# A change to a kernel

A Trainium2 kernel in raw Bass. Each change is traced through the code before it is run; then its result is given, and at the end why.

## The inputs

From the reference program:

~~~python
kernel_name = 'mk_decoder_postln_d2_seqx_r8_72f971'
~~~

The reference program's inputs, by name, type and shape:

~~~text
x: float32 [8, 256, 128]
ctx_1024: float32 [8, 256, 128]
L0_attn_wq: float32 [128, 128]
L0_attn_wk: float32 [128, 128]
L0_attn_wv: float32 [128, 128]
L0_attn_wo: float32 [128, 128]
L0_attn_Aq: float32 [128, 8]
L0_attn_Bq: float32 [8, 128]
L0_attn_Av: float32 [128, 8]
L0_attn_Bv: float32 [8, 128]
L0_xattn_W_Q: float32 [128, 128]
L0_xattn_b_Q: float32 [128]
L0_xattn_W_K: float32 [128, 128]
L0_xattn_b_K: float32 [128]
L0_xattn_W_V: float32 [128, 128]
L0_xattn_b_V: float32 [128]
L0_xattn_W_O: float32 [128, 128]
L0_xattn_b_O: float32 [128]
L0_ffn_weight_q: int8 [128, 128]
L0_ffn_weight_scale: float32 [128]
L0_ffn_bias: float32 [128]
L1_attn_Wq: float32 [128, 128]
L1_attn_Wk: float32 [128, 128]
L1_attn_Wv: float32 [128, 128]
L1_attn_Wb: float32 [128, 4]
L1_attn_conv_q_w: float32 [128, 4]
L1_attn_conv_k_w: float32 [128, 4]
L1_attn_conv_v_w: float32 [128, 4]
L1_attn_fir_short_w: float32 [4, 32, 5]
L1_attn_fir_long_w: float32 [4, 32, 64]
L1_attn_mlp_w1: float32 [144, 128]
L1_attn_mlp_b1: float32 [128]
L1_attn_mlp_w2: float32 [128, 4]
L1_attn_mlp_b2: float32 [4]
L1_attn_log_temp: float32 [4, 1]
L1_attn_o_norm_w: float32 [32]
L1_attn_Wo: float32 [128, 128]
L1_xattn_Wq: float32 [128, 128]
L1_xattn_bq: float32 [128]
L1_xattn_Wk: float32 [128, 128]
L1_xattn_bk: float32 [128]
L1_xattn_Wv: float32 [128, 128]
L1_xattn_bv: float32 [128]
L1_xattn_Wo: float32 [128, 128]
L1_xattn_bo: float32 [128]
L1_ffn_Wg: float32 [128, 16]
L1_ffn_bg: float32 [16]
L1_ffn_bias: float32 [16]
L1_ffn_W1: float32 [16, 128, 256]
L1_ffn_b1: float32 [16, 256]
L1_ffn_W2: float32 [16, 256, 128]
L1_ffn_b2: float32 [16, 128]
~~~

## The kernel

This version passes the check below. Parts that the changes do not touch are left out, as marked.

~~~python
from contextlib import ExitStack
import concourse.bass as bass
import numpy as np
from concourse import mybir
F32 = mybir.dt.float32
BF16 = mybir.dt.bfloat16
I32 = mybir.dt.int32
ACT = mybir.ActivationFunctionType
ALU = mybir.AluOpType
AX = mybir.AxisListType
P = 128
B, S = 8, 256
GB = 2
G = B // GB
T = GB * S
NT = T // P
# ... lines 17 to 63 left out
PER = {}
# ... lines 65 to 81 left out
def decoder(nc, A, out):
    ctx = ExitStack()
    with ctx:
        def sb(name, shape, dt=F32, life=None):
            return (life or ctx).enter_context(nc.sbuf_tensor(name, shape, dt))
        sems = {}
        def sem(name):
            name = STEPS[name][0] if name in STEPS else name
            if name not in sems:
                sems[name] = ctx.enter_context(nc.semaphore("s_" + name.replace(".", "_")))
            return sems[name]
        def at(name, i, n):
            if name not in STEPS:
                return sem(name), i.value(PER[name], n)
            kind, earlier = STEPS[name]
            return sem(name), i.value(PER[kind], n + earlier + BEFORE.get(kind, 0))
        def stage(kind, prefix, counts):
            for signal, n in counts.items():
                shared = f"{kind}.{signal}"
                STEPS[f"{prefix}.{signal}"] = (shared, PER.get(shared, 0))
                STAGE[f"{prefix}.{signal}"] = n
                PER[shared] = PER.get(shared, 0) + n
        bkA = ctx.enter_context(nc.psum_tensor("bkA", [P, 2, 512], F32))
        bkB = ctx.enter_context(nc.psum_tensor("bkB", [P, 2, 2, 512], F32))
        bkC = ctx.enter_context(nc.psum_tensor("bkC", [P, 512], F32))
        bkD = ctx.enter_context(nc.psum_tensor("bkD", [P, 512], F32))
# ... lines 108 to 122 left out
        ident = w("ident")
# ... lines 124 to 146 left out
        lnv = sb("lnv", [P, NT])
        r0 = sb("r0", [P, NT])
# ... lines 149 to 153 left out
        xs = sb("xs", [P, NT])
# ... lines 155 to 286 left out
        def attention_dve(dve, p, i, rope, causal, bias):
            def rc(name):
                return w(name).rearrange("p (o s) -> p o s", o=1).to_broadcast([P, GB, S])
            for n in range(2):
                bank = bkA if n == 0 else bkB[:, 0]
                if rope:
# ... lines 293 to 296 left out
                    nc.vector.tensor_tensor(v3(rt[:, 1, :]), v3(bank[:, 1, :]), rc("rope_s"), ALU.mult).then_inc(sem(f"{p}.rot"), 1)
# ... lines 298 to 300 left out
                else:
                    dve.wait_ge(*at(f"{p}.proj", i, n + 1))
                    b = w(f"{p}_bq" if n == 0 else f"{p}_bk")
                    nc.vector.tensor_scalar(qf[:, n, :], bank[:, 0, :], b, None, ALU.add).then_inc(sem(f"{p}.rot"), 1)
# ... lines 305 to 313 left out
            def max_parts(b):
# ... lines 315 to 320 left out
                nc.vector.tensor_tensor(mr[:, 0], m, mx16[:, :, :, 0:8], ALU.subtract).then_inc(s, 1)
# ... lines 322 to 324 left out
                nc.vector.tensor_tensor(mr[:, 1], mr[:, 0], mx16[:, :, :, 8:16], ALU.subtract).then_inc(s, 1)
# ... lines 326 to 361 left out
        def attention_act(act, p, i, rope, causal):
            s1, s2 = sem(f"{p}.p1"), sem(f"{p}.p2")
            for n in range(2):
                act.wait_ge(*at(f"{p}.rot", i, (3 if rope else 1) * (n + 1)))
                nc.scalar.copy(part[:, n, 0, :], qf[:, n, :]).then_inc(s1, 1)
            act.wait_ge(*at(f"{p}.proj", i, STAGE[f"{p}.proj"]))
            nc.scalar.copy(vaug[:, :, :, 0:DH],
                           bkB[:, 1, 0, :].rearrange("k (t h d) -> k t h d", t=NT, h=H)).then_inc(sem(f"{p}.v"), 1)
            for n in range(2):
                act.wait_ge(*at(f"{p}.res", i, n + 1))
                nc.scalar.copy(part[:, n, 1, :], resid[:, n, :]).then_inc(s2, 1)
            pairs = H // 2
            for b in range(GB):
# ... lines 375 to 377 left out
                nc.scalar.mul(nmT[:, :, :].rearrange("c t q -> c (t q)"), bkA16[:, 0:S], -1.0).then_inc(sem(f"{p}.nmT"), 1)
                for j in range(pairs):
# ... lines 380 to 384 left out
                    nc.scalar.activation(pT[:, n % 2, 0:wd], bkB[:, n % 2, :, :].rearrange("k t c -> k (t c)")[:, 0:wd],
                                         ACT.Exp, scale=SCALE).then_inc(sem(f"{p}.exp"), 1)
            act.wait_ge(*at(f"{p}.oT_ps", i, 1))
            nc.scalar.copy(oT[:, :], bkD[:, :]).then_inc(sem(f"{p}.oT"), 1)
        def attention_pool(pool, p, i, rope, causal):
            for n in range(2):
                pool.wait_ge(*at(f"{p}.p1", i, n + 1))
                nc.gpsimd.tensor_tensor(resid[:, n, :], qf[:, n, :], part[:, n, 0, :], ALU.subtract).then_inc(sem(f"{p}.res"), 1)
            for n in range(2):
                pool.wait_ge(*at(f"{p}.p2", i, n + 1))
                pool.wait_ge(*at(f"{p}.res", i, n + 1))
                nc.gpsimd.tensor_tensor(part[:, n, 2, :], resid[:, n, :], part[:, n, 1, :], ALU.subtract).then_inc(sem(f"{p}.p3"), 1)
# ... lines 397 to 410 left out
        def norm_dve(dve, p, i, y_ready):
# ... lines 412 to 417 left out
            nc.vector.tensor_tensor(bdif[:, :], bst[:, :, 1], bst[:, :, 4], ALU.subtract).then_inc(s, 1)
# ... lines 419 to 424 left out
            dve.wait_ge(*at(f"{p}.r0", i, 1))
            s = sem(f"{p}.newton")
            nc.vector.scalar_tensor_tensor(out=ra[:, :], in0=var[:, :], scalar=LN_EPS, in1=r0[:, :], op0=ALU.add, op1=ALU.mult).then_inc(s, 1)
            dve.wait_ge(*at(f"{p}.newton", i, 1))
            nc.vector.tensor_tensor(rb[:, :], ra[:, :], r0[:, :], ALU.mult).then_inc(s, 1)
            dve.wait_ge(*at(f"{p}.newton", i, 2))
            nc.vector.tensor_scalar(ra[:, :], rb[:, :], -0.5, 1.5, ALU.mult, ALU.add).then_inc(s, 1)
            dve.wait_ge(*at(f"{p}.newton", i, 3))
            nc.vector.tensor_tensor(rstd[:, :], ra[:, :], r0[:, :], ALU.mult).then_inc(s, 1)
            dve.wait_ge(*at(f"{p}.newton", i, 4))
            for t in range(NT):
                nc.vector.tensor_scalar(xg[:, t, :], y[:, t, :], mean[:, t:t + 1], rstd[:, t:t + 1], ALU.subtract, ALU.mult).then_inc(sem(f"{p}.x"), 1)
        def norm_act(act, p, i, dst):
            act.wait_ge(*at(f"{p}.mv", i, 6))
            nc.scalar.activation(lnv[:, :], var[:, :], ACT.Ln, bias=eps_ln[:, :]).then_inc(sem(f"{p}.lnv"), 1)
            act.wait_ge(*at(f"{p}.lnv", i, 1))
            nc.scalar.activation(r0[:, :], lnv[:, :], ACT.Exp, scale=-0.5).then_inc(sem(f"{p}.r0"), 1)
            if dst is not None:
                act.wait_ge(*at(f"{p}.xT_ps", i, 1))
                nc.scalar.copy(dst, bkA[:, 1, :].rearrange("c (b s) -> c b s", b=GB)).then_inc(sem(f"{p}.xT"), 1)
# ... lines 445 to 452 left out
        def ffn_dve(dve, i):
# ... lines 454 to 456 left out
            nc.vector.tensor_scalar(xs[:, :], am[:, :], 1e-6, 1.0 / 127.0, ALU.max, ALU.mult).then_inc(sem("F.xs"), 1)
            dve.wait_ge(*at("F.xs", i, 1))
            nc.vector.reciprocal(rxs[:, :], xs[:, :]).then_inc(sem("F.rxs"), 1)
# ... lines 460 to 465 left out
            nc.vector.tensor_scalar(xq16[:, :, :], xq[:, :, :], MAGIC, None, ALU.subtract).then_inc(sem("F.xq"), 1)
# ... lines 467 to 473 left out
        def ffn_pool(pool, i):
            pool.wait_ge(*at("n1.x", i, NT))
            pool.wait_ge(*at("F.xq", i, 1))
            nc.gpsimd.tensor_tensor(xq[:, :, :], xg[:, :, :],
                                    w("ffn_b").rearrange("p (o c) -> p o c", o=1).to_broadcast([P, NT, P]),
                                    ALU.add).then_inc(sem("F.xb"), 1)
        def ffn_pe(pe, i):
# ... lines 481 to 485 left out
            for t in range(NT):
                mm = nc.tensor.matmul(bkA[:, 0, t * P:(t + 1) * P], xqT[:, t * P:(t + 1) * P], ffn_w16[:, :], start=True, stop=True)
            mm.then_inc(sem("F.acc"), 1)
        def ffn_act(act, i):
            act.wait_ge(*at("F.xqT_ps", i, 1))
            nc.scalar.copy(xqT[:, :], bkD16[:, 0:T]).then_inc(sem("F.xqT"), 1)
        TAPS, SHORT, LONG = 4, 5, 64
        NH, DV, BLK = 4, 32, 32
        LEVELS = 5
        NU = P // BLK
        first = ExitStack()
        xTp = sb("xTp", [P, GB, TAPS - 1 + S], life=first)
        conv_bc = sb("conv_bc", [P, TAPS, 3 * P], life=first)
        Wqkv = sb("Wqkv", [P, 3 * P], life=first)
        DW = sb("DW", [P, DCOLS], life=first)
        qkv = sb("qkv", [P, NT, 3 * P], life=first)
        sq = sb("sq", [P, NT, 2 * NH, DV], life=first)
# ... lines 503 to 531 stand in the diff
            pe.wait_ge(*at("n2.xT", i, 1))
            for t in range(NT):
                c = TAPS - 1 + (t % 2) * P
                mm = nc.tensor.matmul(bkD[:, t * NH:(t + 1) * NH], xTp[:, t // 2, c:c + P], dw("Wb"), start=True, stop=True)
            mm.then_inc(sem("D.z"), 1)
            for t in range(NT):
                for j in range(TAPS):
                    c = j + (t % 2) * P
                    mm = nc.tensor.matmul(bkB[:, t // 2, t % 2, 0:3 * P], xTp[:, t // 2, c:c + P], conv_bc[:, j, :],
                                          start=j == 0, stop=j == TAPS - 1)
            mm.then_inc(sem("D.qkv"), 1)
            pe.wait_ge(*at("D.silu", i, 1))
# ... lines 544 to 629 stand in the diff
                                    (sh_tm[:, :, :], sh_d, at("D.shc", i, 1)),
                                    (d_tm[:, :, :, :].rearrange("p b s c -> p (b s) c"), dl_d, at("D.oc", i, 2))):
                sp.wait_ge(*ready)
                sp.dma_start(dst[:, tiles, :], src).then_inc(sem("free"), 16)
        def delta_act(act, i):
            act.wait_ge(*at("D.z", i, 1))
            nc.scalar.activation(ez[:, :], bkD[:, 0:NT * NH], ACT.Exp, scale=-1.0).then_inc(sem("D.ez"), 1)
            act.wait_ge(*at("D.qkv", i, 1))
            nc.scalar.activation(qkv[:, :, :].rearrange("p (a b) c -> p a b c", a=2), bkB[:, :, :, 0:3 * P], ACT.Silu).then_inc(sem("D.silu"), 1)
# ... lines 639 to 680 stand in the diff
            dve.wait_ge(*at("D.ez", i, 1))
            nc.vector.tensor_scalar(eb[:, :], ez[:, :], 1.0, None, ALU.add).then_inc(sem("D.beta"), 1)
            dve.wait_ge(*at("D.beta", i, 1))
# ... lines 684 to 690 stand in the diff
            nc.vector.tensor_tensor(rsb[:, :], rsa[:, :], rs0[:, :], ALU.mult).then_inc(s, 1)
            dve.wait_ge(*at("D.newton", i, 2))
            nc.vector.tensor_scalar(rsa[:, :], rsb[:, :], -0.5, 1.5, ALU.mult, ALU.add).then_inc(s, 1)
            dve.wait_ge(*at("D.newton", i, 3))
            nc.vector.tensor_tensor(rn[:, :], rsa[:, :], rs0[:, :], ALU.mult).then_inc(s, 1)
            dve.wait_ge(*at("D.newton", i, 4))
# ... lines 697 to 748 stand in the diff
        c_view = A["ctx"].rearrange("(n p) c -> p n c", p=P)
        out_view = out.rearrange("(n p) c -> p n c", p=P)
        @block.sync
        def _(sp):
            for n in range(4):
                sp.dma_start(DW[32 * n:32 * n + 32, :], A["DW"][32 * n:32 * n + 32, :]).then_inc(sem("free"), 16)
            sp.dma_start(lora[:, :], A["lora"]).then_inc(s_lora, 16)
            sp.dma_start(rows[:, :], A["rows"]).then_inc(s_rows, 16)
            sp.dma_start(W[:, :], A["W"]).then_inc(s_w, 16)
            sp.dma_start(conv_bc[:, :, :], A["conv"]).then_inc(sem("load_DW"), 16)
            sp.dma_start(Wqkv[:, :], A["Wqkv"]).then_inc(sem("load_DW"), 16)
            sp.dma_start(ffn_wi[:, :], A["ffn_w"]).then_inc(s_wi, 16)
            i = Turn(sp, "first")
# ... lines 762 to 771 left out
        def _(pool):
            nc.gpsimd.memset(vaug[:, :, :, 0:DH], 0.0).then_inc(s_memset, 1)
            nc.gpsimd.memset(vaug[:, :, :, DH:DH + 1], 1.0).then_inc(s_memset, 1)
            nc.gpsimd.memset(vaug[:, :, :, DH + 1:], 0.0).then_inc(s_memset, 1)
            nc.gpsimd.memset(mx16[:, :, :, :], 0.0).then_inc(s_memset, 1)
            nc.gpsimd.memset(eps_ln[:, :], LN_EPS).then_inc(s_memset, 1)
            nc.gpsimd.memset(xTp[:, :, :], 0.0).then_inc(s_memset, 1)
# ... lines 779 to 784 stand in the diff
                attention_pool(pool, "L0", i, True, True)
                attention_pool(pool, "X0", i, False, False)
                ffn_pool(pool, i)
                delta_pool(pool, k, i)
                i.next()
        @block.vector
        def _(dve):
            dve.wait_ge(s_w, 16)
            nc.vector.tensor_copy(ident16[:, :], ident).then_inc(s_const, 1)
            for n, name in enumerate(("mask_qk", "mask_kq")):
                nc.vector.tensor_copy(mask16[:, n, :, :], w(name).rearrange("p (o c) -> p o c", o=1).to_broadcast([P, 2, P])).then_inc(s_const, 1)
            nc.vector.tensor_copy(sel16[:, :, :], w("sel").rearrange("p (g k) -> p g k", g=HG)).then_inc(s_const, 1)
            dve.wait_ge(s_wi, 16)
            nc.vector.tensor_copy(ffn_w16[:, :], ffn_wi[:, :]).then_inc(s_const, 1)
            dve.wait_ge(s_lora_mm, 1)
            for n, name in enumerate(("L0_q", "L0_qs", "L0_v")):
                nc.vector.scalar_tensor_tensor(out=w(name), in0=bkA[:, 0, n * P:(n + 1) * P], scalar=LORA_SCALE,
                                               in1=w(name), op0=ALU.mult, op1=ALU.add).then_inc(s_lora_w, 1)
# ... lines 803 to 809 stand in the diff
                attention_dve(dve, "L0", i, True, True, False)
                norm_dve(dve, "n0", i, at("L0.y", i, 1))
                attention_dve(dve, "X0", i, False, False, True)
                norm_dve(dve, "n1", i, at("X0.y", i, 1))
                ffn_dve(dve, i)
                norm_dve(dve, "n2", i, at("F.y", i, 1))
                delta_dve(dve, k, i)
# ... lines 817 to 823 stand in the diff
                nc.scalar.copy(xT[:, :], bkA[:, 0, :]).then_inc(sem("xgT"), 1)
                nc.scalar.copy(cT[:, :], bkA[:, 1, :]).then_inc(sem("cgT"), 1)
                attention_act(act, "L0", i, True, True)
                norm_act(act, "n0", i, xT[:, :].rearrange("c (b s) -> c b s", b=GB))
# ... lines 828 to 834 left out
        def _(pe):
            pe.wait_ge(s_lora, 16)
            for n, a in enumerate((0, 0, 1)):
                mm = nc.tensor.matmul(bkA[:, 0, n * P:(n + 1) * P], lora[:, a * P:(a + 1) * P],
                                      lora[:, (2 + n) * P:(3 + n) * P], start=True, stop=True)
# ... lines 840 to 846 stand in the diff
            with pe.Fori(0, G) as k:
                pe.wait_ge(*at("xg", i, 16))
                pe.wait_ge(*at("cg", i, 16))
                for t in range(NT):
                    nc.tensor.transpose(bkA[:, 0, t * P:(t + 1) * P], xg[:, t, :], ident)
                for t in range(NT):
                    mm = nc.tensor.transpose(bkA[:, 1, t * P:(t + 1) * P], cg[:, t, :], ident)
# ... lines 854 to 861 left out
        first.close()
# ... lines 863 to 865 left out
        Tz = sb("Tz", [P, 2, FC, TW], life=filt)
        V2 = sb("V2", [P, G * NT, P], life=filt)
        Vc = sb("Vc", [P, 2, G * NT, FH], life=filt)
        Vp = sb("Vp", [P, 2, G * NT, FH], life=filt)
        LL = sb("LL", [G * NT, P, P], life=filt)
        ll_d = nc.dram_tensor("long_scratch", [B * S, P], F32, kind="Internal").ap().rearrange("(n p) c -> p n c", p=P)
# ... lines 872 to 910 left out
        def _(dve):
# ... lines 912 to 920 left out
            def results(k, u):
                dve.wait_ge(*at("L.fir", i, u + 1))
                nc.vector.tensor_scalar(LL[:, :, bass.ds(k * 2 * FC + u * FH, FH)],
                                        bkB[0:G * NT, u % 2, :, :].rearrange("n a (c j) -> n j (a c)", j=P), 1.0, None, ALU.mult).then_inc(sem("L.ll"), 1)
# ... lines 925 to 990 left out
        heads = lambda a: a.rearrange("p t (h d) -> p (t h) d", d=DV)
# ... lines 992 to 996 left out
        def newton(dve, name, i, var, eps, r0_, a_, b_, out_):
# ... lines 998 to 1006 left out
        def gate_dve(dve, i):
# ... lines 1008 to 1011 left out
            nc.vector.tensor_scalar(gmean[:, :], gs1[:, :], 1.0 / DV, None, ALU.mult).then_inc(sem("G.mean"), 1)
            nc.vector.tensor_reduce(gsa[:, :], x4, AX.X, ALU.add, apply_absolute_value=True).then_inc(sem("G.abs"), 1)
            nc.vector.tensor_scalar(stat(0), tsh(gs1), 1.0 / DV, None, ALU.mult).then_inc(sem("G.st"), 1)
# ... lines 1015 to 1017 left out
            nc.vector.tensor_scalar(stat(2), tsh(gsa), 1.0 / DV, None, ALU.mult).then_inc(sem("G.st"), 1)
            dve.wait_ge(*at("G.xsq", i, 1))
            nc.vector.tensor_reduce(gss[:, :], xc[:, :, :, :].rearrange("p t s (h d) -> p (t s h) d", d=DV), AX.X, ALU.add).then_inc(sem("G.ssq"), 1)
            dve.wait_ge(*at("G.ssq", i, 1))
            dve.wait_ge(*at("G.q", i, 1))
            nc.vector.tensor_scalar(stat(1), tsh(gss), 1.0 / DV, None, ALU.mult).then_inc(sem("G.st"), 1)
# ... lines 1024 to 1026 left out
            dve.wait_ge(*at("G.r0", i, 1))
# ... lines 1028 to 1034 left out
            nc.vector.tensor_tensor(f3(la), bkC[:, 0:NS].rearrange("p (t m) -> p t m", t=NT), hb(mw("b2")), ALU.add).then_inc(s, 1)
# ... lines 1036 to 1040 left out
            nc.vector.tensor_tensor(lc[:, :, :], lb[:, :, :], col(lm[:, :]).to_broadcast([P, NT * NH, 4]), ALU.subtract).then_inc(s, 1)
# ... lines 1042 to 1046 left out
            nc.vector.tensor_tensor(la[:, :, :], le[:, :, :], col(lrec[:, :]).to_broadcast([P, NT * NH, 4]), ALU.mult).then_inc(s, 1)
# ... lines 1048 to 1137 left out
            nc.vector.tensor_tensor(rlg[:, :, :], rt0[:, :, :], rb(mw("bias")), ALU.add).then_inc(s, 1)
# ... lines 1139 to 1179 left out
        def experts_act(act, i):
            act.wait_ge(*at("M.rt", i, 4 + NT))
            nc.scalar.activation(red[:, :], rd[:, :], ACT.Exp).then_inc(sem("M.ed"), 1)
            def relu(e):
                for f in range(HID):
# ... lines 1185 to 1187 left out
                    nc.scalar.activation(hr[:, e % 2, f, :], bkB[:, e % 2, f, :], ACT.Relu,
                                         bias=mw("eb1")[:, 2 * e + f:2 * e + f + 1]).then_inc(sem("M.relu"), 1)
# ... lines 1190 to 1199 left out
        def experts_pe(pe, i):
# ... lines 1201 to 1215 left out
            def down(e):
                pe.wait_ge(*at("M.h", i, e + 1))
                for f in range(HID):
                    c = MAT["W2"][0] + (e * HID + f) * P
                    mm = nc.tensor.matmul(bkC[:, :], MW[:, c:c + P], hT[:, e % 2, f, :], start=False, stop=e == NE - 1 and f == HID - 1,
                                          skip_group_check=True)
# ... lines 1222 to 1365 left out
def _layout2(inputs):
    f = lambda n: np.asarray(inputs[n])
    D = np.zeros((P, DCOLS), np.float32)
# ... lines 1369 to 1379 left out
    short = np.zeros((P, 5, P), np.float32)
    for k in range(5):
        short[np.arange(P), k, np.arange(P)] = f("L1_attn_fir_short_w").reshape(P, 5)[:, k]
    put("short", short.reshape(P, -1))
    conv = np.concatenate([f("L1_attn_conv_q_w"), f("L1_attn_conv_k_w"), f("L1_attn_conv_v_w")]).T
    M = np.zeros((P, MCOLS), np.float32)
# ... lines 1386 to 1422 left out
~~~

## The check

Each version is built for the chip and then run in the instruction-level simulator with its race detector on. The run must end, and the outputs must be finite and agree with the reference within bounds. A version can fail by a data race, a semaphore race, a deadlock, NaN or inf, wrong values, a read of memory that it has not written, or a refusal by the build. The simulator fills memory that was never written with NaN and refuses most reads of bytes that still belong to an earlier tile.

## Change 1, to the kernel above

~~~diff
--- before.py
+++ after.py
@@ -503,29 +503,35 @@
         ez, eb, beta = (sb(n, [P, NT * NH], life=first) for n in ("ez", "eb", "beta"))
         ss, lss, rs0, rsa, rsb, rn = (sb(n, [P, NT * 2 * NH], life=first) for n in ("ss", "lss", "rs0", "rsa", "rsb", "rn"))
         qkn = sb("qkn", [P, NT, 2 * NH, DV], life=first)
-        vb = sb("vb", [P, NT, NH, DV], life=first)
-        kb = sb("kb", [P, NT, NH, DV], life=first)
-        kT = sb("kT", [P, NT, 3 * P], life=first)
+        vkb = sb("vkb", [P, NT, 2, NH, DV], life=first)
+        vb, kb = vkb[:, :, 0], vkb[:, :, 1]
+        kT = sb("kT", [P, NT, 2 * P], life=first)
+        kz = sb("kz", [P, 2, NH, P], life=first)
         MT = sb("MT", [P, NT, NH, 2 * P], life=first)
         Cm = sb("Cm", [P, 2, NT * NH, P], life=first)
         LT = sb("LT", [P, NT * NH, P], life=first)
         TTf = sb("TTf", [P, NT * NH, P], life=first)
         Tc, TcT, Xs = (sb(n, [P, NT * NH, BLK], life=first) for n in ("Tc", "TcT", "Xs"))
-        rr = sb("rr", [P, GB, NH, DV], life=first)
-        uu = sb("uu", [P, GB, NH, DV], life=first)
-        wv = sb("wv", [P, GB, NH, DV], life=first)
+        zb = qkv[:, :, 0:2 * P].rearrange("p t (a h d) -> p t a h d", a=2, h=NH)
+        uz = sq[:, :, :, :].rearrange("p t (a h) d -> p t a h d", a=2)
+        u1 = sb("u1", [P, GB, NH, DV], life=first)
+        wT = sb("wT", [P, GB, P], life=first)
         Sbd = sb("Sbd", [P, GB, P], life=first)
         vTp = sb("vTp", [P, GB, SHORT - 1 + S], life=first)
         d_tm = sb("d_tm", [P, GB, 2, P], life=first)
         sh_tm = sb("sh_tm", [P, NT, P], life=first)
         eps_l2 = sb("eps_l2", [P, 1], life=first)
-        PER.update({"D.z": 1, "D.qkv": 1, "D.ez": 1, "D.silu": 1, "D.beta": 2, "D.sq": 1, "D.ss": 1, "D.lss": 1,
-                    "D.rs0": 1, "D.newton": 4, "D.qkn": 1, "D.vkb": 2, "D.tr": NT, "D.trc": NT,
-                    "D.gram": NT, "D.msk": NT, "D.cm": LEVELS, "D.lt": 1, "D.mmX": LEVELS, "D.tc": LEVELS,
-                    "D.tcT": LEVELS, "D.expA": 2 * LEVELS, "D.expD": 2 * LEVELS, "D.xs": LEVELS - 1,
-                    "D.mmY": LEVELS - 1, "D.ks": 1, "D.r": 1, "D.u": 2 * NU, "D.uc": 2 * NU, "D.lu": 2 * (NU - 1),
-                    "D.w": 2 * (NU - 1), "D.S": 1, "D.Sbd": 1, "D.o": 2, "D.oc": 2, "D.vT": 1, "D.vTc": 1,
-                    "D.sh": 1, "D.shc": 1})
+        PER.update({"D.z": 1, "D.qkv": 1, "D.ez": 1, "D.silu": 1, "D.beta": 2, "D.sq": 1, "D.ss": 1,
+                    "D.qkn": 1, "D.vkb": 2, "D.tr": NT + 1, "D.trc": NT, "D.kz": NT * NH,
+                    "D.gram": NT, "D.msk": NT + 1, "D.cm": LEVELS - 1, "D.lt": 1, "D.mmX": 2 * LEVELS, "D.tc": 2 * LEVELS,
+                    "D.tcT": 2 * LEVELS, "D.expA": 4 * LEVELS + 4, "D.expD": 4 * LEVELS + 4, "D.xs": 2 * (LEVELS - 1),
+                    "D.mmY": 2 * (LEVELS - 1), "D.g": NT, "D.mmZ": 2 * NU, "D.zz": 2 * (NU - 1) + 1, "D.uz": 3,
+                    "D.state": 3, "D.Sbd": 1, "D.o": 2, "D.oc": 2,
+                    "D.vT": 1, "D.vTc": 1, "D.sh": 1, "D.shc": 1})
+        half = lambda a: slice(NT * NH // 2 * a, NT * NH // 2 * (a + 1))
+        X_bank = lambda a: (bkC, bkD)[a][:, 0:NT * NH // 2 * BLK].rearrange("p (m c) -> p m c", c=BLK)
+        Y_bank = lambda a: bkB[:, 0, a, 0:NT * NH // 2 * BLK].rearrange("p (m c) -> p m c", c=BLK)
+        Z_bank = bkA[:, :, :].rearrange("p b (s a h d) -> p (b s) a h d", s=2, a=2, h=NH)
         def dw(name):
             return DW[:, DAT[name][0]:DAT[name][1]]
         def delta_pe(pe, i):
@@ -544,86 +550,96 @@
             for t in range(NT):
                 mm = nc.tensor.transpose(bkC[:, t * P:(t + 1) * P], qkv[:, t, 2 * P:3 * P], ident)
             mm.then_inc(sem("D.vT"), 1)
+            pe.wait_ge(*at("D.vTc", i, 1))
+            for t in range(NT):
+                for j in range(SHORT):
+                    c = j + (t % 2) * P
+                    mm = nc.tensor.matmul(bkD[:, t * P:(t + 1) * P], vTp[:, t // 2, c:c + P], dw("short")[:, j * P:(j + 1) * P],
+                                          start=j == 0, stop=j == SHORT - 1)
+            mm.then_inc(sem("D.sh"), 1)
             pe.wait_ge(*at("D.qkn", i, 1))
             pe.wait_ge(*at("D.vkb", i, 2))
             for t in range(NT):
+                mm = nc.tensor.transpose(bkC[:, t * P:(t + 1) * P], qkn[:, t, NH:2 * NH, :].rearrange("q h d -> q (h d)"), ident)
+            mm.then_inc(sem("D.tr"), 1)
+            for t in range(NT):
                 if t >= 2:
                     pe.wait_ge(*at("D.trc", i, t - 1))
-                for n, a in enumerate((qkn[:, t, NH:2 * NH, :], kb[:, t, :, :], qkn[:, t, 0:NH, :])):
+                for n, a in enumerate((kb[:, t, :, :], qkn[:, t, 0:NH, :])):
                     mm = nc.tensor.transpose(bkA[:, t % 2, n * P:(n + 1) * P], a.rearrange("q h d -> q (h d)"), ident)
                 mm.then_inc(sem("D.tr"), 1)
             for t in range(NT):
                 pe.wait_ge(*at("D.trc", i, t + 1))
-                if t:
-                    pe.wait_ge(*at("D.msk", i, t))
+                pe.wait_ge(*at("D.kz", i, NH * (t + 1)))
+                if t >= 2:
+                    pe.wait_ge(*at("D.msk", i, t - 1))
                 for h in range(NH):
-                    r = slice(DV * h, DV * (h + 1))
-                    mm = nc.tensor.matmul(bkB[:, h // 2, h % 2, 0:2 * P], kT[r, t, 0:P], kT[r, t, P:3 * P], start=True, stop=True)
+                    mm = nc.tensor.matmul(bkB[:, t % 2, h // 2, h % 2 * 2 * P:(h % 2 + 1) * 2 * P], kz[:, t % 2, h, :], kT[:, t, :],
+                                          start=True, stop=True)
                 mm.then_inc(sem("D.gram"), 1)
-            pe.wait_ge(*at("D.vTc", i, 1))
-            for t in range(NT):
-                for j in range(SHORT):
-                    c = j + (t % 2) * P
-                    mm = nc.tensor.matmul(bkA[:, 1, t * P:(t + 1) * P], vTp[:, t // 2, c:c + P], dw("short")[:, j * P:(j + 1) * P],
-                                          start=j == 0, stop=j == SHORT - 1)
-            mm.then_inc(sem("D.sh"), 1)
             for l in range(LEVELS):
-                pe.wait_ge(*at("D.cm", i, l + 1))
-                if l:
-                    pe.wait_ge(*at("D.tc", i, l))
-                for m in range(NT * NH):
-                    rhs = dw("ident32") if l == 0 else Tc[:, m, :]
-                    mm = nc.tensor.matmul(bkC[:, m * BLK:(m + 1) * BLK], Cm[:, l % 2, m, :], rhs, start=True, stop=True)
-                mm.then_inc(sem("D.mmX"), 1)
-                if l:
-                    pe.wait_ge(*at("D.xs", i, l))
-                    pe.wait_ge(*at("D.expA", i, 2 * l))
-                    pe.wait_ge(*at("D.expD", i, 2 * l))
-                    for m in range(NT * NH):
-                        mm = nc.tensor.matmul(bkD[:, m * BLK:(m + 1) * BLK], TTf[:, m, :], Xs[:, m, :], start=True, stop=True)
+                for a in range(2):
+                    if a == 0:
+                        pe.wait_ge(*(at("D.cm", i, l) if l else at("D.msk", i, NT + 1)))
+                    if l:
+                        pe.wait_ge(*at("D.tc", i, 2 * (l - 1) + a + 1))
+                    for m in range(8):
+                        rhs = Tc[:, 8 * a + m, :] if l else dw("ident32")
+                        mm = nc.tensor.matmul(X_bank(a)[:, m, :], Cm[:, l % 2, 8 * a + m, :], rhs, start=True, stop=True)
+                    mm.then_inc(sem("D.mmX"), 1)
+                for a in range(2 if l else 0):
+                    pe.wait_ge(*at("D.xs", i, 2 * (l - 1) + a + 1))
+                    pe.wait_ge(*at("D.expA", i, 4 * (l - 1) + 2 * a + 2))
+                    pe.wait_ge(*at("D.expD", i, 4 * (l - 1) + 2 * a + 2))
+                    for m in range(8):
+                        mm = nc.tensor.matmul(Y_bank(a)[:, m, :], TTf[:, 8 * a + m, :], Xs[:, 8 * a + m, :], start=True, stop=True)
                     mm.then_inc(sem("D.mmY"), 1)
-            pe.wait_ge(*at("D.expA", i, 2 * LEVELS))
-            pe.wait_ge(*at("D.expD", i, 2 * LEVELS))
+            pe.wait_ge(*at("D.expA", i, 4 * LEVELS + 2))
+            pe.wait_ge(*at("D.expD", i, 4 * LEVELS + 2))
             pe.wait_ge(*at("D.lt", i, 1))
-            for s in range(2):
-                if s:
-                    pe.wait_ge(*at("D.Sbd", i, 1))
-                    for b in range(GB):
-                        mm = nc.tensor.matmul(bkD[:, b * P:(b + 1) * P], kT[:, 2 * b + 1, P:2 * P], Sbd[:, b, :], start=True, stop=True)
-                    mm.then_inc(sem("D.ks"), 1)
-                    pe.wait_ge(*at("D.r", i, 1))
-                for n in range(NU):
-                    if n:
-                        pe.wait_ge(*at("D.uc", i, NU * s + n))
-                        for b in range(GB):
-                            for h in range(NH):
-                                mm = nc.tensor.matmul(bkD[:, b * P + h * DV:b * P + (h + 1) * DV], LT[:, (2 * b + s) * NH + h, :],
-                                                      uu[:, b, h, :], start=True, stop=True)
-                        mm.then_inc(sem("D.lu"), 1)
-                        pe.wait_ge(*at("D.w", i, (NU - 1) * s + n))
-                    for b in range(GB):
+            for t in range(NT):
+                for h in range(NH):
+                    mm = nc.tensor.matmul(bkB[:, t // 2, t % 2, h * P:(h + 1) * P], Cm[:, 1, t * NH + h, :], LT[:, t * NH + h, :],
+                                          start=True, stop=True)
+                mm.then_inc(sem("D.g"), 1)
+            for n in range(NU):
+                for b in range(GB):
+                    if n == 0:
+                        pe.wait_ge(*at("D.expA" if b else "D.expD", i, 4 * LEVELS + 4))
+                    else:
+                        pe.wait_ge(*at("D.zz", i, 2 * (n - 1) + b + 1))
+                    for t in (2 * b, 2 * b + 1):
                         for h in range(NH):
-                            rhs = wv[:, b, h, :] if n else rr[:, b, h, :] if s else vb[:, 2 * b, h, :]
-                            mm = nc.tensor.matmul(bkC[:, b * P + h * DV:b * P + (h + 1) * DV], TTf[:, (2 * b + s) * NH + h, :],
-                                                  rhs, start=True, stop=True)
-                    mm.then_inc(sem("D.u"), 1)
-                pe.wait_ge(*at("D.uc", i, NU * (s + 1)))
-                if s == 0:
-                    for b in range(GB):
-                        mm = nc.tensor.matmul(bkD[:, b * P:(b + 1) * P], qkn[:, 2 * b, NH:2 * NH, :].rearrange("q h d -> q (h d)"),
-                                              uu[:, b, :, :].rearrange("q h d -> q (h d)"), start=True, stop=True)
-                    mm.then_inc(sem("D.S"), 1)
-                else:
-                    pe.wait_ge(*at("D.oc", i, 1))
-                for b in range(GB):
-                    t = 2 * b + s
-                    if s:
-                        nc.tensor.matmul(bkA[:, 0, b * P:(b + 1) * P], kT[:, t, 2 * P:3 * P], Sbd[:, b, :],
-                                         start=True, stop=False, skip_group_check=True)
-                    for h in range(NH):
-                        mm = nc.tensor.matmul(bkA[:, 0, b * P + h * DV:b * P + (h + 1) * DV], MT[:, t, h, P:2 * P], uu[:, b, h, :],
-                                              start=s == 0, stop=True, skip_group_check=True)
-                mm.then_inc(sem("D.o"), 1)
+                            m = t * NH + h
+                            mm = nc.tensor.matmul(Z_bank[:, t, :, h, :], (LT if n + 1 < NU else TTf)[:, m, :],
+                                                  (zb if n else vkb)[:, t, :, h, :], start=True, stop=True)
+                    mm.then_inc(sem("D.mmZ"), 1)
+            pe.wait_ge(*at("D.uz", i, 2))
+            for b in range(GB):
+                mm = nc.tensor.matmul(bkD[:, b * P:(b + 1) * P], qkn[:, 2 * b, NH:2 * NH, :].rearrange("q h d -> q (h d)"),
+                                      uz[:, 2 * b, 0, :, :].rearrange("q h d -> q (h d)"), start=True, stop=True)
+            mm.then_inc(sem("D.state"), 1)
+            for b in range(GB):
+                mm = nc.tensor.transpose(bkC[:, b * P:(b + 1) * P], uz[:, 2 * b + 1, 1, :, :].rearrange("q h d -> q (h d)"), ident)
+            mm.then_inc(sem("D.state"), 1)
+            for b in range(GB):
+                for h in range(NH):
+                    mm = nc.tensor.matmul(bkB[:, 0, 0, b * P + h * DV:b * P + (h + 1) * DV], MT[:, 2 * b, h, P:2 * P], uz[:, 2 * b, 0, h, :],
+                                          start=True, stop=True, skip_group_check=True)
+            mm.then_inc(sem("D.o"), 1)
+            pe.wait_ge(*at("D.Sbd", i, 1))
+            pe.wait_ge(*at("D.uz", i, 3))
+            for b in range(GB):
+                mm = nc.tensor.matmul(bkD[:, b * P:(b + 1) * P], wT[:, b, :], Sbd[:, b, :], start=True, stop=True)
+            mm.then_inc(sem("D.state"), 1)
+            pe.wait_ge(*at("D.zz", i, 2 * (NU - 1) + 1))
+            for b in range(GB):
+                nc.tensor.matmul(bkB[:, 0, 1, b * P:(b + 1) * P], kT[:, 2 * b + 1, P:2 * P], Sbd[:, b, :],
+                                 start=True, stop=False, skip_group_check=True)
+                for h in range(NH):
+                    mm = nc.tensor.matmul(bkB[:, 0, 1, b * P + h * DV:b * P + (h + 1) * DV], MT[:, 2 * b + 1, h, P:2 * P], u1[:, b, h, :],
+                                          start=False, stop=True, skip_group_check=True)
+            mm.then_inc(sem("D.o"), 1)
         def delta_sp(sp, k, i):
             tiles = bass.ds(k * NT, NT)
             for src, dst, ready in ((qkv[:, :, 2 * P:3 * P], v_d, at("D.silu", i, 1)), (xg[:, :, :], x3_d, at("n2.x", i, NT)),
@@ -639,42 +655,49 @@
             act.wait_ge(*at("D.vT", i, 1))
             nc.scalar.copy(vTp[:, :, SHORT - 1:], bkC[:, :].rearrange("c (b s) -> c b s", b=GB)).then_inc(sem("D.vTc"), 1)
             act.wait_ge(*at("D.ss", i, 1))
-            nc.scalar.activation(lss[:, :], ss[:, :], ACT.Ln, bias=eps_l2[:, :]).then_inc(sem("D.lss"), 1)
-            act.wait_ge(*at("D.lss", i, 1))
-            nc.scalar.activation(rs0[:, :], lss[:, :], ACT.Exp, scale=-0.5).then_inc(sem("D.rs0"), 1)
-            for t in range(NT):
-                act.wait_ge(*at("D.tr", i, t + 1))
-                nc.scalar.copy(kT[:, t, :], bkA[:, t % 2, 0:3 * P]).then_inc(sem("D.trc"), 1)
+            nc.scalar.activation(lss[:, :], ss[:, :], ACT.Ln, bias=eps_l2[:, :]).then_inc(sem("D.lnv"), 1)
+            act.wait_ge(*at("D.lnv", i, 1))
+            nc.scalar.activation(rs0[:, :], lss[:, :], ACT.Exp, scale=-0.5).then_inc(sem("D.r0"), 1)
+            for t in range(NT):
+                act.wait_ge(*at("D.tr", i, t + 2))
+                nc.scalar.copy(kT[:, t, :], bkA[:, t % 2, 0:2 * P]).then_inc(sem("D.trc"), 1)
             for l in range(LEVELS):
-                if l:
-                    act.wait_ge(*at("D.mmX", i, l + 1))
-                    nc.scalar.copy(Xs[:, :, :], bkC[:, :].rearrange("p (m c) -> p m c", c=BLK)).then_inc(sem("D.xs"), 1)
-                act.wait_ge(*at("D.tcT", i, l + 1))
-                for k in (0, 1):
-                    r = slice(BLK * k, BLK * (k + 1))
-                    nc.scalar.copy(TTf[r, :, r], TcT[r, :, :]).then_inc(sem("D.expA"), 1)
-            for n in range(2 * NU):
-                act.wait_ge(*at("D.u", i, n + 1))
-                if n == NU:
-                    act.wait_ge(*at("D.o", i, 1))
-                nc.scalar.copy(uu[:, :, :, :], bkC[:, 0:GB * P].rearrange("p (b h d) -> p b h d", b=GB, h=NH)).then_inc(sem("D.uc"), 1)
+                for a in range(2 if l else 0):
+                    act.wait_ge(*at("D.mmX", i, 2 * l + a + 1))
+                    nc.scalar.copy(Xs[:, half(a), :], X_bank(a)).then_inc(sem("D.xs"), 1)
+                for a in range(2):
+                    act.wait_ge(*at("D.tcT", i, 2 * l + a + 1))
+                    for k in (0, 1):
+                        r = slice(BLK * k, BLK * (k + 1))
+                        nc.scalar.copy(TTf[r, half(a), r], TcT[r, half(a), :]).then_inc(sem("D.expA"), 1)
+            for k in (0, 1):
+                r = slice(BLK * k, BLK * (k + 1))
+                nc.scalar.copy(Cm[r, 1, :, r], Tc[r, :, :]).then_inc(sem("D.expA"), 1)
+            for t in (2, 3):
+                act.wait_ge(*at("D.g", i, t + 1))
+                nc.scalar.copy(LT[:, t * NH:(t + 1) * NH, :], bkB[:, t // 2, t % 2, :].rearrange("p (h c) -> p h c", h=NH)).then_inc(sem("D.expA"), 1)
+            for b in range(GB):
+                act.wait_ge(*at("D.mmZ", i, 2 * (NU - 1) + b + 1))
+                nc.scalar.copy(uz[:, 2 * b:2 * b + 2, :, :, :], Z_bank[:, 2 * b:2 * b + 2]).then_inc(sem("D.uz"), 1)
+            act.wait_ge(*at("D.state", i, 2))
+            nc.scalar.copy(wT[:, :, :], bkC[:, 0:GB * P].rearrange("p (b c) -> p b c", b=GB)).then_inc(sem("D.uz"), 1)
         def delta_pool(pool, k, i):
             pool.wait_ge(*at("D.silu", i, 1))
             qk = qkv[:, :, 0:2 * P].rearrange("p t (h d) -> p t h d", d=DV)
             nc.gpsimd.tensor_tensor(sq[:, :, :, :], qk, qk, ALU.mult).then_inc(sem("D.sq"), 1)
             bb = beta[:, :].rearrange("p (t h o) -> p t h o", h=NH, o=1).to_broadcast([P, NT, NH, DV])
             pool.wait_ge(*at("D.beta", i, 2))
-            nc.gpsimd.tensor_tensor(vb[:, :, :, :], qkv[:, :, 2 * P:3 * P].rearrange("p t (h d) -> p t h d", d=DV), bb, ALU.mult).then_inc(sem("D.vkb"), 1)
+            nc.gpsimd.tensor_tensor(vb, qkv[:, :, 2 * P:3 * P].rearrange("p t (h d) -> p t h d", d=DV), bb, ALU.mult).then_inc(sem("D.vkb"), 1)
             pool.wait_ge(*at("D.qkn", i, 1))
-            nc.gpsimd.tensor_tensor(kb[:, :, :, :], qkn[:, :, NH:2 * NH, :], bb, ALU.mult).then_inc(sem("D.vkb"), 1)
+            nc.gpsimd.tensor_tensor(kb, qkn[:, :, NH:2 * NH, :], bb, ALU.mult).then_inc(sem("D.vkb"), 1)
             A = MT[:, :, :, 0:P].rearrange("p t h c -> p (t h) c")
             def masked(out, name, done):
                 nc.gpsimd.tensor_tensor(out, A, dw(name).rearrange("p (o c) -> p o c", o=1).to_broadcast([P, NT * NH, P]),
                                         ALU.mult).then_inc(done, 1)
             pool.wait_ge(*at("D.msk", i, NT))
-            for l in range(LEVELS):
+            for l in range(1, LEVELS):
                 if l >= 2:
-                    pool.wait_ge(*at("D.mmX", i, l - 1))
+                    pool.wait_ge(*at("D.mmX", i, 2 * (l - 1)))
                 masked(Cm[:, l % 2, :, :], f"level{l}", sem("D.cm"))
             masked(LT[:, :, :], "off", sem("D.lt"))
         def delta_dve(dve, k, i):
@@ -684,7 +707,7 @@
             nc.vector.reciprocal(beta[:, :], eb[:, :]).then_inc(sem("D.beta"), 1)
             dve.wait_ge(*at("D.sq", i, 1))
             nc.vector.tensor_reduce(ss[:, :].rearrange("p (t h) -> p t h", t=NT), sq[:, :, :, :], AX.X, ALU.add).then_inc(sem("D.ss"), 1)
-            dve.wait_ge(*at("D.rs0", i, 1))
+            dve.wait_ge(*at("D.r0", i, 1))
             s = sem("D.newton")
             nc.vector.scalar_tensor_tensor(out=rsa[:, :], in0=ss[:, :], scalar=1e-6, in1=rs0[:, :], op0=ALU.add, op1=ALU.mult).then_inc(s, 1)
             dve.wait_ge(*at("D.newton", i, 1))
@@ -697,52 +720,73 @@
             nc.vector.tensor_tensor(qkn[:, :, :, :], qkv[:, :, 0:2 * P].rearrange("p t (h d) -> p t h d", d=DV),
                                     rn[:, :].rearrange("p (t h o) -> p t h o", t=NT, o=1).to_broadcast([P, NT, 2 * NH, DV]),
                                     ALU.mult).then_inc(sem("D.qkn"), 1)
-            for t in range(NT):
-                dve.wait_ge(*at("D.gram", i, t + 1))
-                nc.vector.tensor_tensor(MT[:, t, :, :], bkB[:, :, :, 0:2 * P].rearrange("p a b c -> p (a b) c"),
-                                        dw("mask2").rearrange("p (o c) -> p o c", o=1).to_broadcast([P, NH, 2 * P]),
-                                        ALU.mult).then_inc(sem("D.msk"), 1)
             dve.wait_ge(*at("D.sh", i, 1))
-            nc.vector.tensor_copy(sh_tm[:, :, :], bkA[:, 1, :].rearrange("p (t c) -> p t c", t=NT)).then_inc(sem("D.shc"), 1)
+            nc.vector.tensor_copy(sh_tm[:, :, :], bkD[:, :].rearrange("p (t c) -> p t c", t=NT)).then_inc(sem("D.shc"), 1)
+            for t in range(NT + 2):
+                if t < NT:
+                    if t == 0:
+                        dve.wait_ge(*at("D.tr", i, 1))
+                    if t >= 2:
+                        dve.wait_ge(*at("D.gram", i, t - 1))
+                    for h in range(NH):
+                        r = slice(DV * h, DV * (h + 1))
+                        nc.vector.tensor_copy(kz[r, t % 2, h, :], bkC[r, t * P:(t + 1) * P]).then_inc(sem("D.kz"), 1)
+                if t >= 2:
+                    dve.wait_ge(*at("D.gram", i, t - 1))
+                    nc.vector.tensor_tensor(MT[:, t - 2, :, :], bkB[:, t % 2, :, :].rearrange("p a (b c) -> p (a b) c", b=2),
+                                            dw("mask2").rearrange("p (o c) -> p o c", o=1).to_broadcast([P, NH, 2 * P]),
+                                            ALU.mult).then_inc(sem("D.msk"), 1)
+            dve.wait_ge(*at("D.msk", i, NT))
+            nc.vector.tensor_tensor(Cm[:, 0, :, :], MT[:, :, :, 0:P].rearrange("p t h c -> p (t h) c"),
+                                    dw("level0").rearrange("p (o c) -> p o c", o=1).to_broadcast([P, NT * NH, P]),
+                                    ALU.mult).then_inc(sem("D.msk"), 1)
             for l in range(LEVELS):
-                if l == 0:
-                    dve.wait_ge(*at("D.mmX", i, 1))
-                    prev, new = dw("ident32").rearrange("p (o c) -> p o c", o=1).to_broadcast([P, NT * NH, BLK]), bkC
-                else:
-                    dve.wait_ge(*at("D.mmY", i, l))
-                    prev, new = Tc[:, :, :], bkD
-                nc.vector.tensor_tensor(Tc[:, :, :], prev, new[:, :].rearrange("p (m c) -> p m c", c=BLK), ALU.subtract).then_inc(sem("D.tc"), 1)
-                dve.wait_ge(*at("D.tc", i, l + 1))
-                if l:
-                    dve.wait_ge(*at("D.expA", i, 2 * l))
-                nc.vector.transpose(TcT[:, :, :].rearrange("p m c -> p (m c)"), Tc[:, :, :].rearrange("p m c -> p (m c)")).then_inc(sem("D.tcT"), 1)
-                dve.wait_ge(*at("D.tcT", i, l + 1))
-                for n in (2, 3):
-                    r = slice(BLK * n, BLK * (n + 1))
-                    nc.vector.tensor_copy(TTf[r, :, r], TcT[r, :, :]).then_inc(sem("D.expD"), 1)
-            ps = lambda bank: bank[:, 0:GB * P].rearrange("p (b h d) -> p b h d", b=GB, h=NH)
-            rows4 = lambda a, s: a.rearrange("p (b s) h d -> p s b h d", s=2)[:, s]
-            for s in range(2):
-                if s:
-                    dve.wait_ge(*at("D.ks", i, 1))
-                    nc.vector.tensor_tensor(rr[:, :, :, :], rows4(vb[:, :, :, :], 1), ps(bkD), ALU.subtract).then_inc(sem("D.r"), 1)
-                for n in range(1, NU):
-                    dve.wait_ge(*at("D.lu", i, (NU - 1) * s + n))
-                    if s:
-                        dve.wait_ge(*at("D.r", i, 1))
-                    nc.vector.tensor_tensor(wv[:, :, :, :], rr[:, :, :, :] if s else rows4(vb[:, :, :, :], 0), ps(bkD), ALU.subtract).then_inc(sem("D.w"), 1)
-                if s == 0:
-                    dve.wait_ge(*at("D.S", i, 1))
-                    nc.vector.tensor_tensor(Sbd[:, :, :], bkD[:, 0:GB * P].rearrange("p (b c) -> p b c", b=GB),
-                                            dw("heads").rearrange("p (o c) -> p o c", o=1).to_broadcast([P, GB, P]),
-                                            ALU.mult).then_inc(sem("D.Sbd"), 1)
-                dve.wait_ge(*at("D.o", i, s + 1))
-                nc.vector.tensor_copy(d_tm[:, :, s, :], bkA[:, 0, 0:GB * P].rearrange("p (b c) -> p b c", b=GB)).then_inc(sem("D.oc"), 1)
+                for a in range(2):
+                    if l == 0:
+                        dve.wait_ge(*at("D.mmX", i, a + 1))
+                        prev, new = dw("ident32").rearrange("p (o c) -> p o c", o=1).to_broadcast([P, NT * NH // 2, BLK]), X_bank(a)
+                    else:
+                        dve.wait_ge(*at("D.mmY", i, 2 * (l - 1) + a + 1))
+                        prev, new = Tc[:, half(a), :], Y_bank(a)
+                    nc.vector.tensor_tensor(Tc[:, half(a), :], prev, new, ALU.subtract).then_inc(sem("D.tc"), 1)
+                    dve.wait_ge(*at("D.tc", i, 2 * l + a + 1))
+                    if l:
+                        dve.wait_ge(*at("D.expA", i, 4 * (l - 1) + 2 * a + 2))
+                    nc.vector.transpose(TcT[:, half(a), :].rearrange("p m c -> p (m c)"),
+                                        Tc[:, half(a), :].rearrange("p m c -> p (m c)")).then_inc(sem("D.tcT"), 1)
+                    dve.wait_ge(*at("D.tcT", i, 2 * l + a + 1))
+                    for n in (2, 3):
+                        r = slice(BLK * n, BLK * (n + 1))
+                        nc.vector.tensor_copy(TTf[r, half(a), r], TcT[r, half(a), :]).then_inc(sem("D.expD"), 1)
+            for n in (2, 3):
+                r = slice(BLK * n, BLK * (n + 1))
+                nc.vector.tensor_copy(Cm[r, 1, :, r], Tc[r, :, :]).then_inc(sem("D.expD"), 1)
+            for t in (0, 1):
+                dve.wait_ge(*at("D.g", i, t + 1))
+                nc.vector.tensor_copy(LT[:, t * NH:(t + 1) * NH, :], bkB[:, t // 2, t % 2, :].rearrange("p (h c) -> p h c", h=NH)).then_inc(sem("D.expD"), 1)
+            for n in range(NU - 1):
+                for b in range(GB):
+                    dve.wait_ge(*at("D.mmZ", i, 2 * n + b + 1))
+                    nc.vector.tensor_tensor(qkv[:, 2 * b:2 * b + 2, 0:2 * P],
+                                            vkb[:, 2 * b:2 * b + 2, :, :, :].rearrange("p t a h d -> p t (a h d)"),
+                                            bkA[:, b, :].rearrange("p (t c) -> p t c", t=2), ALU.subtract).then_inc(sem("D.zz"), 1)
+            dve.wait_ge(*at("D.state", i, 1))
+            nc.vector.tensor_tensor(Sbd[:, :, :], bkD[:, 0:GB * P].rearrange("p (b c) -> p b c", b=GB),
+                                    dw("heads").rearrange("p (o c) -> p o c", o=1).to_broadcast([P, GB, P]),
+                                    ALU.mult).then_inc(sem("D.Sbd"), 1)
+            dve.wait_ge(*at("D.o", i, 1))
+            nc.vector.tensor_copy(d_tm[:, :, 0, :], bkB[:, 0, 0, 0:GB * P].rearrange("p (b c) -> p b c", b=GB)).then_inc(sem("D.oc"), 1)
+            dve.wait_ge(*at("D.state", i, 3))
+            nc.vector.tensor_tensor(u1[:, :, :, :], uz[:, :, 0, :, :].rearrange("p (b s) h d -> p s b h d", s=2)[:, 1],
+                                    bkD[:, 0:GB * P].rearrange("p (b h d) -> p b h d", b=GB, h=NH), ALU.subtract).then_inc(sem("D.zz"), 1)
+            dve.wait_ge(*at("D.o", i, 2))
+            nc.vector.tensor_copy(d_tm[:, :, 1, :], bkB[:, 0, 1, 0:GB * P].rearrange("p (b c) -> p b c", b=GB)).then_inc(sem("D.oc"), 1)
         attention_counts("L0", True)
         attention_counts("X0", False)
         for n, transposed in (("n0", True), ("n1", False), ("n2", True)):
             norm_counts(n, transposed)
-        s_w, s_rows, s_lora, s_x, s_c, s_wi = (sem(n) for n in ("load_w", "load_rows", "load_lora", "load_x", "load_c", "load_wi"))
+        stage("N", "D", {"lnv": 1, "r0": 1, "newton": 4})
+        s_w, s_rows, s_lora, s_wi = (sem(n) for n in ("load_w", "load_rows", "load_lora", "load_wi"))
         s_const, s_lora_mm, s_lora_w, s_memset = (sem(n) for n in ("const", "lora_mm", "lora_w", "memset"))
         block = first.enter_context(nc.Block())
         x_view = A["x"].rearrange("(n p) c -> p n c", p=P)
@@ -779,6 +823,7 @@
             nc.gpsimd.memset(vTp[:, :, :], 0.0).then_inc(s_memset, 1)
             nc.gpsimd.memset(TTf[:, :, :], 0.0).then_inc(s_memset, 1)
             nc.gpsimd.memset(eps_l2[:, :], 1e-6).then_inc(s_memset, 1)
+            nc.gpsimd.memset(kz[:, :, :, :], 0.0).then_inc(s_memset, 1)
             pool.wait_ge(sem("free"), 64)
             i = Turn(pool, "first")
             with pool.Fori(0, G) as k:
@@ -803,7 +848,7 @@
             dve.wait_ge(sem("load_DW"), 32)
             for j in range(TAPS):
                 nc.vector.tensor_tensor(conv_bc[:, j, :], conv_bc[:, j, :], Wqkv[:, :], ALU.mult).then_inc(s_const, 1)
-            dve.wait_ge(s_memset, 9)
+            dve.wait_ge(s_memset, 10)
             dve.wait_ge(sem("free"), 64)
             i = Turn(dve, "first")
             with dve.Fori(0, G) as k:
@@ -817,7 +862,7 @@
                 i.next()
         @block.scalar
         def _(act):
-            act.wait_ge(s_memset, 9)
+            act.wait_ge(s_memset, 10)
             i = Turn(act, "first")
             with act.Fori(0, G) as k:
                 act.wait_ge(*at("xgT_ps", i, 1))
@@ -840,7 +885,7 @@
             mm.then_inc(s_lora_mm, 1)
             pe.wait_ge(s_lora_w, 3)
             pe.wait_ge(s_rows, 16)
-            pe.wait_ge(s_memset, 9)
+            pe.wait_ge(s_memset, 10)
             pe.wait_ge(sem("free"), 64)
             pe.wait_ge(s_const, 5 + TAPS)
             i = Turn(pe, "first")
~~~

### Trace

1. The hunks in order.
 - Buffers: `vb`/`kb` become slices of `vkb`; `kT` loses 128 columns; `kz`, `u1`, `wT` are new; `rr`, `uu`, `wv` go; `zb` aliases `qkv` columns 0:256; `uz` aliases `sq`; the `PER` counts are redrawn; `X_bank` is bkC/bkD, `Y_bank` is bkB[0,a], `Z_bank` is bkA.
 - PE: the short filter moves early into bkD; K is transposed into bkC; gram uses `kz`; levels run in halves; new steps `D.g`, `D.mmZ`, `D.state`; outputs go to bkB[0,0] and bkB[0,1].
 - ACT: half copies, `Cm[r,1]`, `LT` t=2,3, `uz`, `wT`.
 - Pool: `vb`, `kb`, and levels from 1.
 - DVE: `kz`, masks, level 0, halves, `zz`, `Sbd`, `u1`.
 - Setup: `stage("N","D",...)`, `s_x`/`s_c` dropped, one more memset, waits of 10.

2. Space. `kT` −2048 B, `kz` 2·4·128·4 = +4096, `rr/uu/wv` −3072, `u1` and `wT` +2048: net +1024 B per partition. The total cannot be formed from the printed lines.

3. Memset count. Printed: vaug three, mx16, eps_ln, xTp, vTp, TTf, eps_l2 = 9; `kz` makes 10. DVE, ACT and PE wait 10, so the zeros of `kz` precede its first partial write.

4. Is bkD free for the short filter? Its last user is `D.z`, read by ACT's `ez`. PE waits `at("D.vTc", i, 1)`, and ACT is strict FIFO with `vTc` after `ez` and `silu`. The same wait frees bkC for the K transposes. DVE copies `sh_tm` from bkD before the `kz` copies, and PE next writes bkD only after `D.msk` 5, later in DVE order.

5. The `kz` and gram ring.
 - DVE t=0: waits `D.tr` 1, four copies, `D.kz` 4. t=1: 8.
 - t=2: waits gram 1, refills slot 0 (`kz` 12), masks MT[0] from bkB[0], msk 1. t=3: gram 2, `kz` 16, msk 2. t=4 and 5: gram 3 and 4, msk 3 and 4. Then level 0 waits msk 4 and gives 5.
 - PE t=0 needs trc 1 and kz 4; t=2 needs trc 3, kz 12, msk 1; t=3 needs kz 16, msk 2.
 - Could this lock? kz 12 needs only gram 1, msk 1 needs only gram 1; no cycle. Slot 0 is refilled after gram 1 completes, and bkB[:, t%2] is rewritten after its mask. Counts match `NT * NH` and `NT + 1`.
 - Values: row block h of `kz[:, ., h]` holds K of head h and the rest is zero, so K=128 gives the product of head h alone. `kT` is now kb in 0:P and q in P:2P; output is 256 columns at h%2·256, inside one bank.

6. Transposes in bkA: `D.tr` reaches t+2 for tile t, ACT waits t+2, and PE waits trc t−1 from t=2, which frees the slot.

7. Levels.
 - `D.mmX` reaches 2l+a+1, total 10. Pool at l waits 2(l−1): l=2 waits 2, both halves of level 0, before overwriting `Cm[:,0]`; l=4 waits 6, level 2 done. PE waits `D.cm` l; Pool makes 4.
 - X bank: at l=1 half 0, bkC was read by DVE, tc 1 awaited. At l=3, ACT's read at l=2 is xs 3 and 4, awaited before mmY of l=2.
 - Y bank a: DVE's read at l−1 is tc 2(l−1)+a+1, awaited before mmX. The first use follows the masks.
 - `TTf`: mmY at l=1, a=1 needs expA 4 and expD 4, produced by level 0. Overwriting at l follows DVE's wait on mmY 2(l−1)+a+1.
 - `TcT` at l=4, a=1: DVE waits expA 16, the end of level 3. `Xs` is rewritten after mmX of the next level, issued after the earlier mmY on a PE that completes matmuls in order.
 - Each half has its own bank, so with these waits no two engines share a bank at once.

8. Does reusing `Cm[:, 1]` leave old numbers outside the diagonal blocks? It last held level 3. The five levels serve a 32-wide block and "off" serves the rest; `TTf`, zero outside the diagonal blocks, served as T in the passing code. A level mask would thus be zero outside them, and the two pairs of copies replace all four diagonal blocks. The mask data are left out, so this rests on that structure. Ordering: ACT has waited tcT 10, DVE tc 10, and level 3's reads ended before mmX 9.

9. Algebra. `Cm` and `LT` hold L transposed; `TTf` is the transpose of T, so `Tc` is T. `Cm[:,1]` as weights with rhs `LT` gives TᵀLᵀ = (L T)ᵀ, which as weights applies L T. Then z0 = v and z = v − L T z three times, and the last pass applies `TTf`: u = T z3. With four blocks this equals the old u = T(v − L u) recurrence. Chunk 1: u1 = u_v − W S, with W from the beta·k half: the same solution as subtracting kb·S first.

10. `D.g` and `LT`. PE waits expA 22 and expD 22: 20 from levels plus 2. DVE rewrites LT tiles 0,1 after g 1,2, ACT tiles 2,3 after g 3,4; totals 24 match. mmZ n=0 waits expD 24 for b=0 and expA 24 for b=1, each the engine that wrote those tiles.

11. `Z_bank`. Tiles 2b, 2b+1 fill bank b exactly (2·256). Each matmul has start=True over its own 64 columns; clearing bits keeps data, and none accumulates. DVE waits mmZ 2n+b+1 before reading the bank and overwriting `zb`; PE waits zz 2(n−1)+b+1 before the next pass. n=1, b=0: zz 1; n=3, b=1: zz 6. `zb` covers columns 0:256 while the SP store of v reads 256:384, disjoint. Earlier readers of q,k (`sq`, `qkn`) ended before `D.tr`.

12. Tail.
 - `uz` aliases `sq`, last read by DVE for `D.ss`, which ACT awaited. ACT's `uz` 1,2 follow mmZ 7,8.
 - state 1 in bkD, state 2 in bkC; ACT reads bkC for uz 3, DVE reads bkD for `Sbd`. State 3 waits both, then rewrites bkD. DVE forms `u1` (zz 7, matching 2·3+1).
 - Output 1 in bkB[0,0] and output 2 in bkB[0,1]; both banks' G data were read by DVE before expD 24. PE writes bank 1 only after zz 7, which DVE raises after its read of bank 0.
 - Accumulation: for b=1 start=True clears the bits of b=0, whose group is complete; for each b the start=False matmuls add onto columns just set.

13. Shared names. `stage("N","D",...)` runs after the three norms are counted and before any block, and D runs after them, so ACT and DVE increments stay in order whether or not the norms use "N". `norm_counts` and `BEFORE` are left out. No printed line uses `s_x` or `s_c`; loads use "xg" and "cg".

14. Next turn. `kz`, `LT`, `Cm` and `vkb` are rewritten only behind `D.silu` or later of the new turn, which PE reaches after finishing the old one. The guards on `sh_tm` and `d_tm` against stores are not printed.

15. Weighing. No fault follows from the printed lines. The riskiest access is the overwrite of `Cm[:, 1]` with T, closed by `at("D.expA", i, 4 * LEVELS + 2)` and its expD twin before `D.g`, with the level masks' zeros outside the blocks. The remaining doubts are the space total and the unseen `BEFORE`. The forecast is that the version passes.

Verdict before the run: it passes the check (chance of passing: 84 in 100).

### Result

The version passed the check.

## Why change 1 passed

A near version failed with a data race:

~~~text
PsumBankConflict: PSUM bank conflict (core 0): Activation READ(bkA) and the earlier DVE READ(bkA) both use PSUM bank 0, partitions 0-31, and nothing orders them: the earlier instruction is DVE instruction #216 and engine Activation is only synchronized with DVE instructions through #214.
Prior Instruction I-887 : DVE TensorCopy wait:S[s_D_tr]>=R[DVE_wait_first_0] out=[dt.float32@kz_set:[[1024, 32], [1, 128]]] in=[dt.float32@bkA_set:[[1024, 32], [1, 128]]]  update:S[s_D_kz]++1
Current Instruction I-1376 : ACT TensorCopy wait:S[s_D_tr]>=R[Activation_wait_first_2] out=[dt.float32@kT_set:[[1024, 128], [1, 256]]] in=[dt.float32@bkA_set+128:[[1024, 128], [1, 256]]]  update:S[s_D_trc]++1
~~~

From that version to this one:

~~~diff
--- before.py
+++ after.py
@@ -523,5 +523,5 @@
         eps_l2 = sb("eps_l2", [P, 1], life=first)
         PER.update({"D.z": 1, "D.qkv": 1, "D.ez": 1, "D.silu": 1, "D.beta": 2, "D.sq": 1, "D.ss": 1,
-                    "D.qkn": 1, "D.vkb": 2, "D.tr": NT, "D.trc": NT, "D.kz": NT * NH,
+                    "D.qkn": 1, "D.vkb": 2, "D.tr": NT + 1, "D.trc": NT, "D.kz": NT * NH,
                     "D.gram": NT, "D.msk": NT + 1, "D.cm": LEVELS - 1, "D.lt": 1, "D.mmX": 2 * LEVELS, "D.tc": 2 * LEVELS,
                     "D.tcT": 2 * LEVELS, "D.expA": 4 * LEVELS + 4, "D.expD": 4 * LEVELS + 4, "D.xs": 2 * (LEVELS - 1),
@@ -561,8 +561,10 @@
             pe.wait_ge(*at("D.vkb", i, 2))
             for t in range(NT):
+                mm = nc.tensor.transpose(bkC[:, t * P:(t + 1) * P], qkn[:, t, NH:2 * NH, :].rearrange("q h d -> q (h d)"), ident)
+            mm.then_inc(sem("D.tr"), 1)
+            for t in range(NT):
                 if t >= 2:
                     pe.wait_ge(*at("D.trc", i, t - 1))
-                    pe.wait_ge(*at("D.kz", i, NH * (t - 1)))
-                for n, a in enumerate((qkn[:, t, NH:2 * NH, :], kb[:, t, :, :], qkn[:, t, 0:NH, :])):
+                for n, a in enumerate((kb[:, t, :, :], qkn[:, t, 0:NH, :])):
                     mm = nc.tensor.transpose(bkA[:, t % 2, n * P:(n + 1) * P], a.rearrange("q h d -> q (h d)"), ident)
                 mm.then_inc(sem("D.tr"), 1)
@@ -658,6 +660,6 @@
             nc.scalar.activation(rs0[:, :], lss[:, :], ACT.Exp, scale=-0.5).then_inc(sem("D.r0"), 1)
             for t in range(NT):
-                act.wait_ge(*at("D.tr", i, t + 1))
-                nc.scalar.copy(kT[:, t, :], bkA[:, t % 2, P:3 * P]).then_inc(sem("D.trc"), 1)
+                act.wait_ge(*at("D.tr", i, t + 2))
+                nc.scalar.copy(kT[:, t, :], bkA[:, t % 2, 0:2 * P]).then_inc(sem("D.trc"), 1)
             for l in range(LEVELS):
                 for a in range(2 if l else 0):
@@ -723,10 +725,11 @@
             for t in range(NT + 2):
                 if t < NT:
-                    dve.wait_ge(*at("D.tr", i, t + 1))
+                    if t == 0:
+                        dve.wait_ge(*at("D.tr", i, 1))
                     if t >= 2:
                         dve.wait_ge(*at("D.gram", i, t - 1))
                     for h in range(NH):
                         r = slice(DV * h, DV * (h + 1))
-                        nc.vector.tensor_copy(kz[r, t % 2, h, :], bkA[r, t % 2, 0:P]).then_inc(sem("D.kz"), 1)
+                        nc.vector.tensor_copy(kz[r, t % 2, h, :], bkC[r, t * P:(t + 1) * P]).then_inc(sem("D.kz"), 1)
                 if t >= 2:
                     dve.wait_ge(*at("D.gram", i, t - 1))
~~~

The easy break is the drain of the transposes, which two engines share. ACT copies `kT` from `bkA[:, t % 2, 0:2 * P]` while DVE fills `kz`. DVE now reads `bkC[r, t * P:(t + 1) * P]`, because the K transposes go there before the first bkA tile, with their own `D.tr` increment. ACT waits `t + 2`, DVE waits 1 once.

In the near version K sat at `bkA[:, t % 2, 0:P]` and ACT read `P:3 * P` beside it. For tiles 0 and 1 both engines waited only on `D.tr` (DVE also waits `D.gram` from t=2), so each was ordered after PE and not against the other. The message names the pair: DVE I-887 into `kz`, ACT I-1376 into `kT`, both reads of PSUM bank 0, partitions 0-31. Disjoint columns do not help. The message applies that rule, and the Trainium skill's PSUM page states it too, for a ScalarE read against a VectorE read.

The move needs bkC to be free. Its earlier reader, ACT's `vTp` copy, is awaited through `at("D.vTc", i, 1)`. PE's next write of bkC, in level 0, waits `at("D.msk", i, NT + 1)`, which DVE raises after all 16 `kz` copies. The rest of the bkA hand-off is between PE and ACT, held by `D.trc`. The pass is a simulator result; the chip is not run.

The trace in hindsight. The forecast was right. The pass rests on steps 4 to 7. Step 4 closes the reuse of bkC and bkD, and step 5 recounts correctly: `D.kz` reaches 16, `D.msk` reaches 5, and PE's t=2 needs 12 and 1. Step 6 treats bkA as a matter of PE and ACT alone. It never asks which engines read a bank side by side after `D.tr`, the point where the near version failed, and step 15 calls the `Cm[:, 1]` overwrite riskiest instead. Steps 2, 8, 13 and 14 leaned on left-out lines: the space total, the level masks, `BEFORE` and `norm_counts`, and the store guards. The result settles these doubts for the simulator.

To carry over. When transposed tiles in PSUM are drained by two engines that wait on the same PE semaphore, check that their reads lie in different banks or different 32-partition quadrants, or are ordered against each other, even where both only read and the columns are disjoint.
